# A change to a kernel

A Trainium2 kernel in raw Bass for eight cores. Each change is traced through the code before it is run; then its result is given, and at the end why.

## The inputs

The reference program's inputs, by name, type and shape, before any split over the cores:

~~~text
x: float32 [5120, 64]
adj: float32 [5120, 5120]
L0_gnn_W_u: float32 [64, 64]
L0_gnn_diag_u: float32 [2048]
L0_gnn_par_u: float32 [2]
L0_gnn_W_i: float32 [64, 64]
L0_gnn_diag_i: float32 [3072]
L0_gnn_par_i: float32 [2]
L0_gnn_ln_gamma: float32 [64]
L0_gnn_ln_beta: float32 [64]
L1_gnn_W: float32 [64, 64]
L1_gnn_Theta: float32 [64, 64]
L1_gnn_Wq: float32 [64, 64]
L1_gnn_bq: float32 [64]
L1_gnn_Wv: float32 [64, 64]
L1_gnn_bv: float32 [64]
~~~

## The kernel

This version passes the check below. Parts that the changes do not touch are left out, as marked.

~~~python
import math
import numpy as np
import concourse.bass as bass
import concourse.mybir as mybir
FP32 = mybir.dt.float32
FP32R = mybir.dt.float32r
INT32 = mybir.dt.int32
ALU = mybir.AluOpType
ACT = mybir.ActivationFunctionType
AX = mybir.AxisListType
P = 128
N = 5120
D = 64
NB = N // P
NU = 2048
UB = NU // P
BANK = 512
NQ = N // BANK
PER = BANK // P
CORES = 8
OWN = N // CORES
OB = OWN // P
OUB = NU // CORES // P
PANELS = (1024, 1024, 1024, 1024, 512, 256, 256)
PANEL_AT = tuple(sum(PANELS[:n]) for n in range(len(PANELS)))
CHUNK = (512, 512, 512, 512, 512, 256, 256)
CHUNKS_OF = tuple(cols // chunk for cols, chunk in zip(PANELS, CHUNK))
LATE = 4
LATE_AT = tuple((at - PANEL_AT[LATE]) // P for at in PANEL_AT)
SLOTS = 5
TILE = OB * max(PANELS)
PARTS = CORES
PART = OB
SMALL = 4 * D + NB + 4
def units():
    out = [(0, 0, 2), (0, 2, 3)] + [(0, first, OB) for first in range(OB, NB, OB)]
    for panel in range(1, LATE):
        out += [(panel, first, OB) for first in range(0, NB, OB)]
    out += [(LATE, 0, OB), (LATE, OB, OB)] + [(panel, 0, OB) for panel in range(LATE + 1, len(PANELS))]
    out += [(LATE, first, OB) for first in range(2 * OB, NB, OB)]
    for panel in range(LATE + 1, len(PANELS)):
        out += [(panel, first, OB) for first in range(OB, NB - OB, OB)]
        out += [(panel, NB - OB, OB)] if panel < len(PANELS) - 1 else [(panel, NB - OB, 3), (panel, NB - 2, 2)]
    return out
def places():
    out, fill, at, nth, ends = [], 0, 0, 0, [0]
    for u, (panel, _, n) in enumerate(UNITS):
        size = n * PANELS[panel]
        if at + size > TILE:
            fill, at, nth = fill + 1, 0, 0
            ends.append(u)
        out.append((fill % SLOTS, at, nth, ends[fill - SLOTS + 1] if fill >= SLOTS else 0))
        at, nth = at + size, nth + 1
    return out
def loads():
    counts, out = {}, []
    for slot, _, nth, _ in PLACES:
        counts[slot, nth] = counts.get((slot, nth), 0) + 16
        out.append(counts[slot, nth])
    return out
UNITS = units()
PLACES = places()
LOADED_AT = loads()
FIRST = sum(used == 0 for _, _, _, used in PLACES)
NTHS = 1 + max(nth for _, _, nth, _ in PLACES)
PANEL_END = [max(u for u, unit in enumerate(UNITS) if unit[0] == panel) + 1 for panel in range(len(PANELS))]
EDGE_AT = [(panel, OB) for panel in range(1, len(PANELS))]
ROWS_AT = {(panel, (2 + j) * OB): (2 * j, 2) for panel in range(1, len(PANELS)) for j in range(PANELS[panel - 1] // P // 2)}
TOP_AT = (LATE, 5 * OB)
COPY_ROWS_AT, FOLD_AT = (len(PANELS) - 1, 2 * OB), (len(PANELS) - 1, 4 * OB)
CHUNKS = [(2 * BANK * c, 2 * BANK, 2 * (c % 4)) for c in range(N // (2 * BANK))]
CHUNKS_BESIDE = [(5 * BANK * h + c, cols, bank) for h in range(2)
                 for c, cols, bank in ((0, 2 * BANK, 0), (2 * BANK, 2 * BANK, 2), (4 * BANK, BANK, 7))]
RING_A = 6
RING_B = 4
PAIRS = NB // 2
PAIR_SLOTS = RING_A // 2
TGS = NB // 2
T_BUFS = 5
HALF = 4 * N // 2
LN_EPS = 1e-5
EPS = 1e-6
# ... lines 83 to 89 stand in the diff
class Chain:
    def __init__(self, eng, sem, n=0):
        self.eng, self.sem, self.n = eng, sem, n
    def __call__(self, ins):
        self.n += 1
        ins.then_inc(self.sem, 1)
        self.eng.wait_ge(self.sem, self.n)
def newton(nc, link, y, v, tmp):
    link(nc.vector.tensor_tensor(tmp, y, y, ALU.mult))
    link(nc.vector.scalar_tensor_tensor(tmp, tmp, -0.5, v, ALU.mult, ALU.mult))
    link(nc.vector.scalar_tensor_tensor(y, tmp, 1.5, y, ALU.add, ALU.mult))
def inv_sqrt(nc, link, out, v, sd, tmp):
    link(nc.vector.reciprocal(out, sd))
    newton(nc, link, out, v, tmp)
class Memory:
    def __init__(self, nc, start=None):
        self.nc, self.end = nc, -(-(nc.sbuf_base if start is None else start) // 32) * 32
    def at(self, name, offset, shape, dt=FP32):
        return self.nc.alloc_sbuf_tensor_at(name, shape, dt, offset=offset)
    def take(self, size):
        offset, self.end = self.end, self.end + -(-size // 32) * 32
        assert self.end <= self.nc.sbuf_usable_end, self.end
        return offset
    def new(self, name, shape, dt=FP32):
        size = 4
        for n in shape[1:]:
            size *= n
        return self.at(name, self.take(size), shape, dt)
class Kernel:
    def __init__(self, nc, ins, out):
        self.nc, self.i = nc, ins
        self.sems, self.spare = {}, []
        self.x_v = ins["x"].rearrange("(b p) d -> p b d", p=P)
        self.out_v = out
        self.adj_v = ins["adj"].rearrange("(b p) n -> b p n", p=P)
        self.hp_v = nc.dram_tensor("pruned", (N, N), FP32).ap().rearrange("(b p) n -> b p n", p=P)
        m = Memory(nc)
        self.flag = m.new("flag", [1, 1], INT32)
        self.buffers_at = m.end
        region = [m.take(4 * N) for _ in range(9)]
        self.ring = [m.at(f"ring{r}", region[r], [P, N]) for r in range(RING_A)]
        self.work = [m.at(f"work{r}", region[4 + r], [P, N]) for r in range(2)]
        self.stat_op = m.at("stat_op", region[6], [P, N], FP32R)
        self.mov_hi = m.at("mov_hi", region[7], [P, N], FP32R)
        self.mov_lo = m.at("mov_lo", region[8], [P, N], FP32R)
        self.colsum = m.at("colsum", region[6], [P, 3 * BANK])
        self.colsum_rows = m.at("colsum_rows", region[6] + 12 * BANK, [NB, P])
        self.xn4 = [m.at(f"xn4{r}", region[6] + (12 + 4 * r) * BANK + 4 * P, [P, PER, 2, D]) for r in range(4)]
        self.n_t8 = [m.at(f"n_t8{r}", region[6] + (NQ - 2 + r) * 4 * BANK, [P, BANK]) for r in range(2)]
        self.wide = m.at("wide", region[5], [P, N // 2])
        self.tall = m.at("tall", region[5] + HALF, [P, NB, D])
        self.h = m.at("h", region[6], [P, NB, D])
        self.emb = m.at("emb", region[6] + HALF, [P, NB, D])
        self.xin = m.at("xin", region[7], [P, NB, D])
        self.xc = m.at("xc", region[7] + HALF, [P, NB, D])
        self.sq = m.at("sq", region[8], [P, NB, D])
        self.col_t = m.at("col_t", region[7], [P, N // 2])
        self.col = m.at("col", region[7] + HALF, [P, NB, D])
        self.adj_t = [m.at(f"adj_t{g}", region[7] + g * 4 * BANK, [P, BANK]) for g in range(T_BUFS)]
        o = region[8] + HALF
        self.h_t = [m.at(f"h_t{r}", o + r * 4 * BANK, [D, BANK]) for r in range(2)]
        self.diag_rows = m.at("diag_rows", o + 8 * BANK, [NB, P])
        self.w_ui = [m.at(f"w_{c}", o + 8 * BANK + 4 * P + j * 4 * D, [D, D]) for j, c in enumerate("ui")]
        self.beta = m.at("beta", o + 8 * BANK + 4 * P + 8 * D, [P, D])
        o = region[8]
        self.w_vw = m.at("w_vw", o, [P, 2, 2 * D])
        self.vw = m.at("vw", o + 1024, [P, 2, 2 * D])
        self.h2_t = m.at("h2_t", o + 2560, [P, 2 * P])
        self.n_t = m.at("n_t", o + 3584, [P, P])
        self.ln_in = m.at("ln_in", o + 4096, [P, 2, D])
        self.ln_out = m.at("ln_out", o + 4608, [P, 2, D])
        self.xw_sq = m.at("xw_sq", o + 5120, [P, D])
        self.gamma = m.at("gamma", o + 5376, [P, D])
        self.b_vw = m.at("b_vw", o + 5632, [P, 2 * D])
        self.n_t4 = [m.at(f"n_t4{r}", region[4] + r * 4 * BANK, [D, BANK]) for r in range(2)]
        self.msg = m.at("msg", region[8], [P, NB, D])
        self.g_w = m.at("g_w", region[4] + 24 * BANK, [D, 2 * D])
        self.g_b = m.at("g_b", region[4] + 24 * BANK + 8 * D, [P, D])
        self.g_xw = m.at("g_xw", region[4] + 24 * BANK + 12 * D, [P, PER, D])
        self.g_dv = m.at("g_dv", region[4] + 24 * BANK + 28 * D, [P, 1])
        self.own_out = m.at("own_rows_out", region[0], [P, OB, D])
        self.place = m.at("place", region[1], [P, CORES])
        self.x1 = m.new("x1", [P, NB, D])
        self.n1 = m.new("n1", [P, NB, D])
        self.ident = m.new("ident", [P, P])
        self.sel = m.new("sel", [P, P])
        self.stat_blk = [m.new(f"stat_blk{r}", [P, P], FP32R) for r in range(2)]
        self.e_blk = [m.new(f"e_blk{r}", [P, D]) for r in range(2)]
        self.w_q8 = m.new("w_q8", [P, 2, 2 * D])
        self.b_q2 = m.new("b_q2", [P, 1])
        self.b_q8 = m.new("b_q8", [P, 1])
        self.ones = m.new("ones", [P, 1])
        self.squares = m.new("squares", [P, 2, NB])
        self.ssq_xw, self.sq_n = self.squares[:, 0, :], self.squares[:, 1, :]
        self.norms = m.at("norms", region[8] + (NQ - 1) * 4 * BANK, [P, 2, NB])
        self.inv_norms = m.at("inv_norms", region[8] + (NQ - 1) * 4 * BANK + 8 * NB, [P, 2, NB])
        self.feat_mag = m.new("feat_mag", [P, NB])
        self.structural = m.new("structural", [P, NB])
        self.rows = m.new("rows", [P, NB])
        self.rows2 = m.new("rows2", [P, NB])
        self.rows3 = m.new("rows3", [P, NB])
        self.comp_mask = m.new("comp_mask", [P, NB])
        self.z = m.new("z", [P, NB])
        self.rz = m.new("rz", [P, NB])
        self.inv_norm = m.new("inv_norm", [P, NB])
        self.conn = m.new("conn", [P, NB])
        self.par = m.new("par", [P, 4])
        self.parp = m.new("parp", [P, 2])
        self.bn = [m.new(f"bn{j}", [P, 6]) for j in range(2)]
        self.mv = m.new("mv", [P, 2, 2])
        self.pair = [m.new(f"pair{j}", [P, 2, 1]) for j in range(3)]
        self.one = [m.new(f"one{j}", [P, 1]) for j in range(4)]
        self.mx = m.new("mx", [P, len(CHUNKS_BESIDE)])
        self.nmax = [m.new(f"nmax{r}", [P, 1]) for r in range(2)]
        self.rz_blk = [m.new(f"rz_blk{r}", [P, 1]) for r in range(2)]
        self.row1 = m.new("row1", [1, P])
        self.ones_row = m.new("ones_row", [1, P])
        self.theta = m.new("theta", [D, D])
        self.begun, self.first_stored = self.sem("begun"), self.sem("first_stored")
        self.ps = nc.alloc_psum_tensor("ps", [P, 8 * BANK], FP32)
    def sem(self, name):
        assert name not in self.sems, name
        self.sems[name] = self.spare.pop(0) if self.spare else self.nc.alloc_semaphore(name)
        return self.sems[name]
    def fresh_semaphores(self):
        used = {sem.num: sem for sem in self.sems.values() if sem not in (self.begun, self.first_stored)}
        with self.nc.Block() as block:
            @block.gpsimd
            def _(pool):
                first = min(used)
                for n in range(min(used), max(used) + 1):
                    if n + 1 not in used:
                        pool.sem_clear(range(first, n + 1))
                        first = n + 2
            for engine in (block.sync, block.scalar, block.vector, block.tensor):
# ... lines 225 to 230 stand in the diff
        return [self.sem(f"{name}{j}") for j in range(n)]
    def bank(self, b, cols=BANK, first=0, rows=slice(0, P)):
        return self.ps[rows, b * BANK + first:b * BANK + first + cols]
    def half_acc(self, q, cols=BANK, first=0):
        return self.bank(q // 2, cols, first, slice(D * (q % 2), D * (q % 2) + D))
def load_ring(k, eng, src, loaded, used, ring, down, resident, per=1):
    def load(s, r, turn):
        if s < ring:
            if resident:
                return
        else:
            at_least(eng, used, (s - ring + 1) * per)
        b = NB - 1 - s if down else s
        eng.dma_start(k.ring[slot_of(r, ring, down)][:], src[b]).then_inc(loaded[r], 16)
    for s in range(NB):
        load(s, s % ring, s // ring)
def slot_of(r, ring, down):
    return (NB - 1 - r if down else r) % ring
def wait_loaded(eng, loaded, r, turn, resident):
    at_least(eng, loaded[r], 16 * turn + (0 if resident else 16))
def column_pass(k, tag, src, operand, ring, down=False, resident=False, degrees=False,
                first=None, between=None):
    nc = k.nc
    loaded, used = k.sem_list(f"{tag}_loaded", ring), k.sem(f"{tag}_used")
    placed = k.sem(f"{tag}_operand_placed")
    first, between = first or {}, between or {}
    with nc.Block() as block:
        @block.sync
        def _(sp):
            if "sync" in first:
                first["sync"](sp)
            load_ring(k, sp, src, loaded, used, ring, down, resident)
        @block.gpsimd
        def _(pool):
            if "gpsimd" in first:
                first["gpsimd"](pool)
        @block.scalar
        def _(act):
            if "scalar" in first:
                first["scalar"](act)
            def place(s, r, turn):
                if "scalar" in between and s < ring:
                    between["scalar"](act, s)
                if s >= 2:
                    act.wait_ge(used, s - 1)
                nc.scalar.activation(k.e_blk[r % 2][:], operand[:, NB - 1 - s if down else s, :],
                                     ACT.Copy).then_inc(placed, 1)
            for s in range(NB):
                place(s, s % ring, s // ring)
        @block.vector
        def _(dve):
            if "vector" in first:
                first["vector"](dve)
        @block.tensor
        def _(pe):
            if "tensor" in first:
                first["tensor"](pe)
            def product(s, r, turn):
                if "tensor" in between and s < ring:
                    between["tensor"](pe, s)
                pe.wait_ge(placed, s + 1)
                wait_loaded(pe, loaded, r, turn, resident)
                rows = k.ring[slot_of(r, ring, down)]
                begin = s == 0
                for q in range(NQ):
                    done = nc.tensor.matmul(k.half_acc(q), k.e_blk[r % 2][:], rows[:, q * BANK:(q + 1) * BANK],
                                            start=begin, stop=True, skip_group_check=True)
                if degrees:
                    for q in range(NQ):
                        done = nc.tensor.matmul(k.bank(5 + q // 4, rows=slice(32 * (q % 4), 32 * (q % 4) + 1)),
                                                k.ones[:], rows[:, q * BANK:(q + 1) * BANK],
                                                start=begin, stop=True, skip_group_check=True)
                done.then_inc(used, 1)
            for s in range(NB):
                product(s, s % ring, s // ring)
def by_blocks(k, tag, wide, tall, scale=None):
    nc = k.nc
    out, turned, read = k.sem(f"{tag}_out"), k.sem(f"{tag}_turned"), k.sem(f"{tag}_read")
    tall_v = tall[:].rearrange("p (q h m) d -> p q h m d", h=2, m=PER)
    with nc.Block() as block:
# ... lines 311 to 427 left out
        whole = [P, NB, D]
# ... lines 429 to 471 left out
    order = list(range(BACK_AT + 1)) + ["back"] + list(range(BACK_AT + 1, N_AT + 1)) + ["n"] \
# ... lines 473 to 843 left out
def component_mask(k, tag, layer):
# ... lines 845 to 851 left out
    with nc.Block() as block:
# ... lines 853 to 881 left out
        def _(dve):
# ... lines 883 to 886 left out
            for bank, (first_block, per) in enumerate(SUM_BANKS):
                src = k.bank(bank, per * P).rearrange("p (m h c) -> p h m c", m=per, h=4)[:, :, :, 0]
                dst = k.rows[:, first_block:first_block + 4 * per].rearrange("p (h m) -> p h m", h=4)
                link(nc.vector.tensor_scalar(dst, src, 0.5 / N, None, ALU.mult))
# ... lines 891 to 895 left out
            link(nc.vector.tensor_scalar(k.comp_mask[:], k.rows3[:], k.one[3][:], THRESHOLDS[layer], ALU.mult, ALU.is_ge))
# ... lines 897 to 1043 left out
def rows_times(k, tag, src, weights, bank, cols, consume, before=None, scalar_before=None):
# ... lines 1045 to 1108 left out
def node_operand(k, tag, layer):
# ... lines 1110 to 1114 left out
    with nc.Block() as block:
# ... lines 1116 to 1131 left out
        def _(dve):
# ... lines 1133 to 1142 left out
            link(nc.vector.tensor_scalar(k.rows3[:], k.rows3[:], k.one[3][:], THRESHOLDS[layer], ALU.mult, ALU.is_ge))
# ... lines 1144 to 1230 left out
def remaining_edges(k, tag, layer):
    nc = k.nc
    prune_pass(k, f"{tag}_prune", THRESHOLDS[layer])
# ... lines 1234 to 1256 left out
        self.ring = [m.new(f"own_ring{r}", [P, TILE]) for r in range(SLOTS)]
# ... lines 1258 to 1286 left out
def own_rows(k):
# ... lines 1288 to 1300 left out
    x1_ready, eps_set, gamma_ready = k.sem("own_x1_ready"), k.sem("own_eps_set"), k.sem("own_gamma_ready")
# ... lines 1302 to 1349 left out
    def gpsimd_powers(pool):
        pool.wait_ge(x_loaded, 16)
        nc.gpsimd.tensor_scalar(o.gamma, o.gamma, math.sqrt(D), None, ALU.mult).then_inc(gamma_ready, 1)
# ... lines 1353 to 1391 left out
    def scalar_stream(act):
# ... lines 1393 to 1401 left out
        act.dma_start(k.out_v, o.rest[:]).then_inc(k.first_stored, 16)
# ... lines 1403 to 1409 left out
    def vector_stream(dve):
# ... lines 1411 to 1449 left out
        def flag():
# ... lines 1451 to 1456 left out
            link(nc.vector.tensor_scalar(k.flag[:], o.top_one[:], NO_EDGE_BELOW, None, ALU.is_ge))
        def set_eps(first, count):
            at = H2_BANKS[first] * BANK + D
            nc.vector.memset(k.ps[:, at:at + (count - 1) * BANK + 1:BANK], math.sqrt(D * LN_EPS)).then_inc(eps_set, 1)
# ... lines 1461 to 1617 left out
def select_own(k):
    nc, o = k.nc, k.own_out
    placed, summed, stored = k.sem("place_loaded"), k.sem("chosen_summed"), k.sem("chosen_stored")
    with nc.Block() as block:
        @block.sync
        def _(sp):
            sp.dma_start(k.place[:], k.i["place"].partition_broadcast(P)).then_inc(placed, 16)
            sp.wait_ge(summed, 2 * CORES + 1)
            sp.wait_ge(k.first_stored, 16)
# ... lines 1627 to 1662 left out
def program(nc, ins, out):
# ... lines 1664 to 1667 left out
    for engine in nc.engines.values():
# ... lines 1669 to 1673 left out
    with nc.Block() as block:
        @block.sync
        def _(sp):
            sp.wait_ge(k.first_stored, 16)
# ... lines 1678 to 1685 left out
def slab_of(users, items, c):
    nu, ni = NU // CORES, (N - NU) // CORES
# ... lines 1688 to 1702 left out
    for core in range(CORES):
# ... lines 1704 to 1719 left out
~~~

## The check

Each version is built for the chip and then run in the instruction-level simulator with its race detector on. The run must end, and the outputs must be finite and agree with the reference within bounds. A version can fail by a data race, a semaphore race, a deadlock, NaN or inf, wrong values, a read of memory that it has not written, or a refusal by the build. The simulator fills memory that was never written with NaN and refuses most reads of bytes that still belong to an earlier tile. The race detector takes semaphore waits and drains, with what follows from them, as order. Queue order serves between TensorE's matmuls and transposes, except in the row-tile case below; on another engine it does not order a compute instruction's write after an earlier compute instruction's read, whatever the distance. It also counts as data races, when nothing orders them, two engines on one PSUM bank and 32-partition quadrant, reads included; two matmuls from different row tiles of one tiling mode into one bank and quadrant; and two Pool instructions in which different Q7 cores both read or both write the same 16 partitions, the cores being counted from each operand's start partition. A wait on an engine's compute instruction covers its earlier compute instructions. Most reads of SBUF or PSUM bytes last written under another tensor's name are refused, padding included.

## Change 1, to the kernel above

~~~diff
--- before.py
+++ after.py
@@ -83,7 +83,7 @@
 NORM_MIN = 1e-16
 THRESHOLDS = (0.000244, 0.000244 + (1.0 - 0.9048374180359595) * (0.0003 - 0.000244))
 LOWEST = -3.0e38
-NO_EDGE_BELOW = 0.99 * math.log(N * min(THRESHOLDS)) / 2
+NO_EDGE_BELOW = -1.0
 def at_least(eng, sem, value):
     if value > 0:
         eng.wait_ge(sem, value)
@@ -225,6 +225,7 @@
                 @engine
                 def _(eng):
                     eng.wait_ge(self.begun, 1)
+                    eng.wait_ge(self.first_stored, 16)
         self.sems = {"begun": self.begun, "first_stored": self.first_stored}
         self.spare = [used[n] for n in sorted(used)]
     def sem_list(self, name, n):
~~~

### Trace

1. The hunks.
 - Hunk 1 rebinds the module constant `NO_EDGE_BELOW` to -1.0. Its only printed reader is the `tensor_scalar` that writes `k.flag` from `o.top_one`. No shape, bank, slot or semaphore changes.
 - Hunk 2 adds `eng.wait_ge(self.first_stored, 16)` after `eng.wait_ge(self.begun, 1)` in `fresh_semaphores`, on sync, scalar, vector and tensor. Pool gets no such wait.

2. Value of the old constant: N * min(THRESHOLDS) = 5120 * 0.000244 = 1.24928. Its log is about 0.2226, and times 0.99 / 2 that is about 0.110. The flag used to be 1 only where `top_one` reached 0.110. With -1.0 it is 1 wherever `top_one` >= -1. The immediate is still a finite fp32, and `is_ge` with an INT32 `[1, 1]` output is the same instruction as before, so operand legality does not move.

3. Which way does the flag steer? The name and comparison say that below the bound no edge can survive the threshold, so flag 1 means edges may remain. `remaining_edges`, `component_mask`, `node_operand` and `select_own` then do the general work. The branch itself is in left-out lines (1669 to 1673). On the printed lines hunk 1 sends every core, or every core whose `top_one` is not below -1, down the general path. The bound is a shortcut test, so taking the general path where no edge survives should yield the same function: `comp_mask` and `rows3` are still compared with `THRESHOLDS[layer]`, which is untouched. `NO_EDGE_BELOW` enters no printed arithmetic other than the flag.

4. Can the new wait hang? The incrementer is `act.dma_start(k.out_v, o.rest[:]).then_inc(k.first_stored, 16)`, at the body level of `scalar_stream` in `own_rows`, under no printed condition. It is one DMA with an increment of 16, so the semaphore goes from 0 to 16. If `fresh_semaphores` runs after `own_rows`, Activation has already issued that DMA before it reaches its own wait, and the DMA itself waits on none of the four engines. Could `fresh_semaphores` run first? It evaluates `min(used)` over every semaphore but `begun` and `first_stored`, so some pass must have created semaphores before it; `own_rows` writes the flag and the first result, which fits it being that pass. The call site is left out. The closing `sp.wait_ge(k.first_stored, 16)` in `program` also expects that increment on every path.

5. Can the clear wipe `first_stored` while it is awaited? `used` excludes `begun` and `first_stored`, both allocated in `__init__`. The loop clears `range(first, n + 1)` when n + 1 is not in `used` and then sets `first = n + 2`. Take used = {7, 8, 10}: at n = 8 it clears 7 to 8 and first becomes 10; at n = 9, 10 is in `used`, so nothing happens; at n = 10 it clears 10. A kept number inside the range is skipped. With two adjacent kept numbers the second step gives an empty range, which touches nothing kept. `self.sems` keeps both names afterwards, so a second call still finds `first_stored` at 16 and passes at once.

6. Semaphore race on `first_stored`: the new waits ask for 16, the full count of the single DMA. The Trainium skill's DMA page states that only the full 16 means all data has landed. No other printed line increments it, so no different increment can meet the wait.

7. What does the wait order? `o.rest` belongs to the first pass, whose buffers appear to start again at `buffers_at`, where `ring`, `work` and `stat_op` of the general path lie. The store reads `o.rest` while later passes could overwrite those bytes. Sync, scalar, vector and tensor now start only after that read has ended. It also precedes the final write to the output: `select_own` already has `sp.wait_ge(k.first_stored, 16)`.

8. Pool has no such wait. Could it write over `o.rest` in a later pass? That needs Pool to leave the block alone. Its clears must precede the other engines' reuse of the same semaphores, and no printed semaphore orders that, so the block's end would have to join the engines. The printed lines do not show the join; this stays a small open risk.

9. Does the general path itself run cleanly on the check's data? Its bulk is left out, so its behaviour with few or no surviving edges (a zero `z` under a reciprocal, say) cannot be traced. `EPS`, `LN_EPS` and `NORM_MIN` exist as guards. The diff alters none of it.

10. Weighing: no certain fault appears. The riskiest new access is the general path's overwriting of first-pass buffers beneath the store of `o.rest`, closed for four engines by `eng.wait_ge(self.first_stored, 16)`. The residue is a data race in path lines not printed. The forecast is a pass, through the slower path.

Verdict before the run: it passes the check (chance of passing: 70 in 100).

### Result

The version passed the check.

## Why change 1 passed

A near version failed with a data race:

~~~text
RaceCondition: Single-core race (core 0)
WRITE(w_u_86) without proper synchronization with prior op READ(own_rest_174) that updates first_stored to 16, but this WRITE only waited on first_stored >= 0. Both are SDMA packets (numbered per (queue, engine) ring, over the whole run, in the order their producers registered them): prior is packets on HWDGE queue of Activation (qActDynamicHW) engines 0,1,2,3,4,5,6,7,8,9,10,11,12,13,14,15 (#0 on engine 0); current is packets on HWDGE queue of Activation (qActDynamicHW) engines 0,1,2,3,4,5,6,7,8,9,10,11,12,13,14,15 (#1 on engine 0): the two DMAs spray these bytes over their engines differently [cut]
[cut]
~~~

From that version to this one:

~~~diff
--- before.py
+++ after.py
@@ -226,4 +226,5 @@
                 def _(eng):
                     eng.wait_ge(self.begun, 1)
+                    eng.wait_ge(self.first_stored, 16)
         self.sems = {"begun": self.begun, "first_stored": self.first_stored}
         self.spare = [used[n] for n in sorted(used)]
~~~

The place most likely to break is the reuse of first-pass memory. In `own_rows` Activation issues `act.dma_start(k.out_v, o.rest[:]).then_inc(k.first_stored, 16)`, and `self.first_stored` is left out of the semaphores that `fresh_semaphores` clears, so its count survives into the general path.

The near version lacks only `eng.wait_ge(self.first_stored, 16)`. Its message names the pair: the store's read, `own_rest_174`, and a later write, `w_u_86`, both on Activation's HWDGE queue (#0 and #1 on engine 0), where the write "only waited on first_stored >= 0". Being issued later on the same queue gave no order here: it puts a later write after an earlier read only within one engine's ring. The message adds that the two DMAs spray these bytes over their engines differently, and the DMA page of the Trainium skill says nothing orders DMAs across the 16 engines; the completion semaphore does. With the line, Activation, like sync, vector and tensor, holds all later work until the count is 16, which means the read of `o.rest` has ended.

The kept wait in `select_own` comes before the final store, too late to guard the weight load. `NO_EDGE_BELOW = -1.0` likely sends the run down this general path; the branch is not printed. The new wait does not hang here: the run ended, and the increment is printed under no condition.

On a chip. No chip run of this version is shown, and a pass in the simulator leaves that open.

The trace in hindsight. Step 7 decided it: the store still reads `o.rest` while later passes write over it, and the wait orders them. Steps 4 to 6 rightly close hang, clear and count.

Steps 3 and 4 rested on left-out lines for the branch and the call site, step 7 for the place of `o.rest` ("appear to start again at `buffers_at`"); the near version's message confirms that overlap, with `w_u_86`. Step 8's doubt about Pool and step 9's about the general path are settled for this run by the pass: no race or NaN was reported.

To carry over. When a new pass reuses memory that an earlier DMA store still reads, check that every engine issuing writes there waits for that store's full completion count or is ordered behind such a wait; issuing on the same DMA queue orders such a write after the store's read only where the same DMA engine carries both.
